# A change to a kernel

A Trainium2 kernel in raw Bass. Each change is traced through the code before it is run; then its result is given, and at the end why.

## The inputs

From the reference program:

~~~python
kernel_name = 'mk_seq_postln_d2_jaxref_r8_47fc44'
~~~

The reference program's inputs, by name, type and shape:

~~~text
L0_attn_hidden_states: float32 [4, 256, 256]
L0_attn_Wq: float32 [3072, 256]
L0_attn_Wk: float32 [3072, 256]
L0_attn_Wv: float32 [2048, 256]
L0_attn_Wo: float32 [256, 2048]
L0_ffn_W1: float32 [1024, 256]
L0_ffn_W2: float32 [256, 1024]
L0_ffn_W3: float32 [1024, 256]
L1_attn_norm1_w: float32 [256]
L1_attn_wq: float32 [256, 128]
L1_attn_wk: float32 [256, 128]
L1_attn_wv: float32 [256, 256]
L1_attn_w_ig: float32 [256, 8]
L1_attn_b_ig: float32 [8]
L1_attn_w_fg: float32 [256, 8]
L1_attn_b_fg: float32 [8]
L1_attn_w_og: float32 [256, 256]
L1_attn_mh_w: float32 [256]
L1_attn_w_out: float32 [256, 256]
L1_attn_norm2_w: float32 [256]
L1_attn_w_gate: float32 [256, 1024]
L1_attn_w_up: float32 [256, 1024]
L1_attn_w_down: float32 [1024, 256]
L1_ffn_w_gate: int8 [256, 1024]
L1_ffn_w_up: int8 [256, 1024]
L1_ffn_w_down: int8 [1024, 256]
L1_ffn_s_gate: float32 [1024]
L1_ffn_s_up: float32 [1024]
L1_ffn_s_down: float32 [256]
~~~

## The kernel

This version passes the check below. Parts that the changes do not touch are left out, as marked.

~~~python
import math
import numpy as np
import concourse.bass as bass
from concourse import mybir
from contextlib import ExitStack
F32 = mybir.dt.float32
F32R = mybir.dt.float32r
I8 = mybir.dt.int8
ACT = mybir.ActivationFunctionType
ALU = mybir.AluOpType
AX = mybir.AxisListType
P = 128
B, S, D = 4, 256, 256
TOK = B * S
KT = D // P
TT = S // P
H, DN, DR, DV = 16, 128, 64, 128
HG = 4
NG = H // HG
SLOTS = NG * B
PIECE = 512
GP = 10
RING = 5
FF = 1024
FT = FF // P
SCALE = 1.0 / math.sqrt(DN)
LN_EPS = 1e-5
def attention(nc, keep, x_tok, x_T, w_att, w_ffn0, w2_raw, rope, ident_d, had_d):
    xTh, xTl, WBh, WBl, xres, ident = (keep[k] for k in ("xTh", "xTl", "WBh", "WBl", "xres", "ident"))
    QKh, QKl = keep["QKh"], keep["QKl"]
    rope_f = keep["stage"][:, 0:4 * PIECE].rearrange("p (a n) -> p a n", n=PIECE)
    with ExitStack() as ctx:
# ... lines 33 to 36 left out
        def sem(name):
            return ctx.enter_context(nc.semaphore(name))
# ... lines 39 to 44 left out
        rot_l = sb("rot_l", [P, 2, 2, S], F32R)
# ... lines 46 to 49 left out
        raw = sb("raw", [P, RING, PIECE], F32)
        WOh, WOl = sb("WOh", [P, 2, PIECE], F32R), sb("WOl", [P, 2, PIECE], F32R)
        w2t = sb("w2t", [P, FT, D], F32)
# ... lines 53 to 65 left out
        scr_q = nc.dram_tensor("scr_q", (2, 4, 32, HG, S), F32).ap()
        scr_k = nc.dram_tensor("scr_k", (2, 4, 32, HG, S), F32).ap()
        SC = [pb(f"SC{i}", [P, TT, S]) for i in range(2)]
        PT = pb("PT", [P, TT, S])
# ... lines 70 to 76 stand in the diff
        x_hi = sem("x_hi")
        x_split = sem("x_split")
        raw_in = [sem(f"raw_in{i}") for i in range(RING)]
# ... lines 80 to 85 stand in the diff
        rope_sum = sem("rope_sum")
        rope_hi = sem("rope_hi")
        rope_lo = sem("rope_lo")
        spill_q = sem("spill_q")
        spill_k = sem("spill_k")
        stack_q = sem("stack_q")
        stack_k = sem("stack_k")
        scores_ready = sem("scores_ready")
        rmax_ready = sem("rmax_ready")
        nmax_ready = sem("nmax_ready")
        exp_ready = sem("exp_ready")
        rinv_ready = sem("rinv_ready")
        probs_ready = sem("probs_ready")
# ... lines 99 to 118 left out
        def weights(i, hi):
            return (WBh if hi else WBl)[:, i, :] if i < 8 else (WOh if hi else WOl)[:, i - 8, :]
        place, spare, butterflies = list(range(FT)), FT, []
        for step in (1, 2, 4):
            for i in range(FT):
                if not i & step:
# ... lines 125 to 131 stand in the diff
        def w2_tile(i):
            return w2t[:, i, :] if i < FT else keep["stage"][:, 4 * PIECE:4 * PIECE + D]
        def w_down(hi, i):
            return (QKh if hi else QKl)[:, 0, i, :]
        def x_chunk(hi, c):
            return (xTh if hi else xTl)[:, :, c * S:(c + 1) * S]
        block = ctx.enter_context(nc.Block())
        @block.sync
        def _(sp):
            def spill(s, k, i):
                scr, spilled = ((scr_q, spill_q), (scr_k, spill_k))[i]
                for part, src, done in ((0, rot_h, rope_hi), (1, rot_l, rope_lo)):
                    sp.wait_ge(done, 2 * s + i + 1)
                    for half in range(2):
                        sp.dma_start(scr[k % 2, 2 * part + half].rearrange("p j n -> j p n"),
# ... lines 147 to 153 stand in the diff
                sp.wait_ge(spill_k, 64 * (s + 1))
                for dst, r in ((K2, 0), (K3, 2)):
                    for half in range(2):
                        sp.dma_start(dst[64 * half:64 * half + 64, par, :, :].bitcast(F32),
                                     scr_k[par, r:r + 2].rearrange("r p j n -> (r p) j n")).then_inc(stack_k, 16)
            def load_x(b):
                sp.dma_start(x_raw[:, b, :, :], x_T.rearrange("(t p) (b n) -> b p t n", p=P, b=B)[b]).then_inc(x_in[b], 16)
            def load_first(i):
                sp.dma_start(raw[:, i, :], w_att[0, :, i, :]).then_inc(raw_in[i], 16)
            load_x(0)
            load_first(0)
            load_first(1)
            sp.dma_start(tables[:, :, :, :], rope).then_inc(tab_in, 16)
            for i in range(2, RING):
# ... lines 168 to 170 left out
            for i in range(RING):
                sp.wait_ge(w_split, i + 1)
                sp.dma_start(raw[:, i, :], w_att[0, :, RING + i, :]).then_inc(raw_in[i], 16)
                if i == 1:
                    spill(0, 0, 0)
                if i == 3:
                    spill(0, 0, 1)
# ... lines 178 to 220 stand in the diff
                n = len(lhs)
                for i, ((ah, al), (bh, bl)) in enumerate(zip(lhs, rhs)):
                    pe.matmul(out, ah, bh, start=(i == 0), stop=False)
# ... lines 224 to 255 stand in the diff
                                 [(WBh[:, 6 + t, :], WBl[:, 6 + t, :]) for t in range(KT)])
                last.then_inc(piece_ready, 1)
            def scores(s, k, j):
                u, par, bank = 4 * s + j, k % 2, SC[j % 2]
                if j == 0:
                    pe.wait_ge(stack_q, 16 * (s + 1))
                    pe.wait_ge(stack_k, 64 * (s + 1))
                pe.wait_ge(part_split, 6 * s + j + 1)
                if k > 0 or j >= 2:
                    pe.wait_ge(exp_ready, u - 1)
                for t in range(TT):
                    q, keys = slice(t * P, (t + 1) * P), slice(S, 2 * S)
                    out = bank[:, t, :]
                    pe.matmul(out, QKh[:, par, j, q], QKh[:, par, j, keys], start=True, stop=False)
                    pe.matmul(out, QKh[:, par, j, q], QKl[:, par, j, keys], start=False, stop=False)
                    pe.matmul(out, QKl[:, par, j, q], QKh[:, par, j, keys], start=False, stop=False)
                    pe.matmul(out, Q2[:, par, j, q], K2[:, par, j, :], start=False, stop=False)
                    last = pe.matmul(out, Q2[:, par, j, q], K3[:, par, j, :], start=False, stop=True)
                last.then_inc(scores_ready, 1)
# ... lines 275 to 283 left out
            def values(u, s, k, j, first):
                if j == 0:
                    pe.wait_ge(part_split, 6 * s + 6)
# ... lines 287 to 289 left out
                heads = slice(j * DV, (j + 1) * DV)
                last = three(O[:, 0:S], [(Vh[:, k % 2, t, heads], Vl[:, k % 2, t, heads]) for t in range(TT)],
                             [(PTh[:, j % 2, t, :], PTl[:, j % 2, t, :]) for t in range(TT)])
                last.then_inc(head_ready, 1)
            def output(s, k, first):
                if k % 4 == 0:
                    pe.wait_ge(w_split, GP * ((s // 4 if isinstance(s, int) else group[0]) + 1))
# ... lines 297 to 299 left out
                for t in range(TT):
                    rows = slice(t * P, (t + 1) * P)
                    last = three(OUT[:, t, :], [(OTh[:, k % 2, j, rows], OTl[:, k % 2, j, rows]) for j in range(HG)],
# ... lines 303 to 305 left out
            def tail(q):
                bank = PJ[q % 3]
                if q < 3:
                    pe.wait_ge(part_split, 6 * SLOTS)
# ... lines 310 to 317 left out
                else:
                    pe.wait_ge(x_new, q - 3)
                    for f in range(KT):
                        for t in range(TT):
                            last = pe.transpose(bank[:, f * S + t * P:f * S + (t + 1) * P],
                                                xres[:, TT * (q - 4) + t, f * P:(f + 1) * P], ident[:, :])
                last.then_inc(tail_ready, 1)
            def emit(s, k):
# ... lines 326 to 336 stand in the diff
                    if j == 3 and k > 0:
                        output(s - 1, k - 1, first=(k == 1))
                    if k > 0 or j >= 2:
                        back = (s, k) if j >= 2 else (s - 1, k - 1)
                        values(u - 2, *back, (j - 2) % 4, first=(k == 0 and j == 2))
                    if k == 15:
# ... lines 343 to 350 stand in the diff
                group[0] = g + 1
                for k in range(2, 6):
                    emit(4 * g + k, k)
            for s in (14, 15):
                emit(s, s)
            last_u = 4 * SLOTS - 1
            turn_probs(last_u, 3, False)
            values(last_u - 1, SLOTS - 1, 15, 2, False)
            values(last_u, SLOTS - 1, 15, 3, False)
            tail(6)
            output(SLOTS - 1, 15, False)
        def part_dst(k, p, hi):
            if p < 6:
                return (QKh if hi else QKl)[:, k % 2, p - 2, :]
# ... lines 365 to 372 stand in the diff
                if p < 2:
                    act.wait_ge(rope_sum, 4 * s + 2 * p + 2)
                    if k > 0:
# ... lines 376 to 382 stand in the diff
                for t in range(TT):
                    last = act.activation(probs[:, j % 2, t, :], SC[j % 2][:, t, :], ACT.Exp, scale=SCALE,
                                          bias=nmax[:, j % 2, t:t + 1], accum_out=rsum[:, j % 2, t:t + 1])
# ... lines 386 to 392 left out
            def weight_piece(i, g, free):
                act.wait_ge(*free)
                act.wait_ge(raw_in[i % RING], 32 * g + 16 * (i // RING + 1))
                act.activation(weights(i, True), raw[:, i % RING, :], ACT.Copy).then_inc(w_hi, 1)
            def tail(q):
                act.wait_ge(tail_ready, q + 1)
                if q < 4:
                    act.wait_ge(rope_lo, 2 * SLOTS)
                    act.activation(rope_f[:, q, :], PJ[q % 3][:, :], ACT.Copy)
                    act.activation(w_down(True, q), PJ[q % 3][:, :], ACT.Copy).then_inc(tail_hi, 1)
# ... lines 403 to 409 stand in the diff
                    if k > 0 or j >= 2:
                        act.wait_ge(pT_ready, u - 1)
# ... lines 412 to 428 stand in the diff
                        for q in TAIL[j]:
# ... lines 430 to 436 stand in the diff
            for what, i in START_ACT:
                if what == "x":
                    act.wait_ge(x_in[i], 16)
                    act.activation(x_chunk(True, i), x_raw[:, i, :, :], ACT.Copy).then_inc(x_hi, 1)
# ... lines 441 to 446 stand in the diff
                emit(s, s, 0)
            with act.Fori(0, NG - 1) as g:
                for k in range(2, 6):
                    emit(4 * g + k, k, g + k // 4)
            for s in (14, 15):
                emit(s, s, NG - 1)
            last_u = 4 * SLOTS - 1
            pT(last_u, 3)
            oT(last_u - 1, 15, 2)
            oT(last_u, 15, 3)
            tail(6)
        @block.vector
# ... lines 459 to 465 stand in the diff
                        dve.wait_ge(tab_in, 32)
                    bank = PJ[BANK[p]][:, :].rearrange("p (c n) -> p c n", c=2)
                    for f in range(2):
                        table = tables[:, p, f:f + 1, :].broadcast_to([P, 2, S])
                        last = dve.tensor_tensor(rope_f[:, f, :].rearrange("p (c n) -> p c n", c=2), bank, table,
                                                 ALU.mult)
                    last.then_inc(rope_prod, 1)
                else:
                    dve.wait_ge(part_hi, 6 * s + p - 1)
                    dve.tensor_tensor(part_dst(k, p, False), PJ[BANK[p]][:, :],
                                      part_dst(k, p, True).bitcast(F32), ALU.subtract).then_inc(part_split, 1)
            def row_max(u, j):
                dve.wait_ge(scores_ready, u + 1)
# ... lines 479 to 497 left out
            def accumulate(s, k):
# ... lines 499 to 503 left out
                rows = slice(TT * (k % 4), TT * (k % 4) + TT)
# ... lines 505 to 519 left out
            def split_batch(c):
                dve.wait_ge(tail_hi, 5 + c)
                dve.tensor_tensor(x_chunk(False, c), PJ[(4 + c) % 3][:, :].rearrange("p (t n) -> p t n", t=KT),
                                  x_chunk(True, c).bitcast(F32), ALU.subtract).then_inc(xt_split, 1)
            def emit(s, k):
                for j in range(HG):
# ... lines 526 to 531 stand in the diff
                    if j == ACC_STEP and k > 1:
                        accumulate(s - 2, k - 2)
                    normalise(u, j)
                    if k > 0 or j >= 1:
# ... lines 536 to 541 stand in the diff
                    if k > 0 or j >= 2:
                        oT(u - 2, k if j >= 2 else k - 1, (j - 2) % 4)
                    if k == 15:
                        if j == 0:
                            norm_stats(0)
                        for q in TAIL[j]:
                            if q >= 4:
                                split_batch(q - 4)
                        if j == 1:
                            norm_apply(0)
                            norm_stats(1)
                        if j == 2:
                            norm_apply(1)
            dve.memset(mhalf[:, :], -0.5).then_inc(mh_set, 1)
            for what, i in START_DVE:
                if what == "x":
                    dve.wait_ge(x_hi, i + 1)
                    dve.tensor_tensor(x_chunk(False, i), x_raw[:, i, :, :], x_chunk(True, i).bitcast(F32),
                                      ALU.subtract).then_inc(x_split, 1)
                elif what == "w":
# ... lines 562 to 567 stand in the diff
                emit(s, s)
            with dve.Fori(0, NG - 1) as g:
                for k in range(2, 6):
                    emit(4 * g + k, k)
            for s in (14, 15):
                emit(s, s)
            last_u = 4 * SLOTS - 1
# ... lines 575 to 583 left out
        def _(pool):
            def rotate(s, k, p):
                pool.wait_ge(rope_prod, 2 * s + p + 1)
                if k > 0:
                    pool.wait_ge(rope_lo, 2 * s + p - 1)
# ... lines 589 to 616 stand in the diff
                for i in range(12 * s, 12 * s + 12):
                    dst, a, b, op = butterflies[i]
                    if i:
                        pool.wait_ge(tiles_done, i)
                    pool.tensor_tensor(w2_tile(dst), w2_tile(a), w2_tile(b), op).then_inc(tiles_done, 1)
            with pool.Fori(0, NG - 1) as g:
                for k in range(2, 6):
                    emit(4 * g + k, k, g + (k // 4))
            for s in (14, 15):
                emit(s, s, 3)
            pool.wait_ge(mh_set, 1)
            def split_down(q):
                pool.wait_ge(tail_hi, q + 1)
                pool.tensor_tensor(w_down(False, q), rope_f[:, q, :], w_down(True, q).bitcast(F32),
# ... lines 631 to 644 left out
HM, DQ, DH = 8, 16, 32
# ... lines 646 to 653 left out
def layers(nc, keep, wl_d, wg_d, bg_d, cols_d, mask_d, wm_d, w8_d, sdown_d, out_d):
    xTh, xTl, WBh, WBl, xres, ident, stage, QKh, QKl = (
        keep[k] for k in ("xTh", "xTl", "WBh", "WBl", "xres", "ident", "stage", "QKh", "QKl"))
    with ExitStack() as ctx:
# ... lines 658 to 661 left out
        def sem(name):
            return ctx.enter_context(nc.semaphore(name))
# ... lines 664 to 667 left out
        WI = sb("WI", [P, 12, PIECE], F32R)
        gate_w = WI[:, :, :].rearrange("p a n -> p (a n)")[:, 12 * PIECE - 4 * KT * WIDE:]
        WGh, WGl = (gate_w[:, i * 2 * KT * WIDE:(i + 1) * 2 * KT * WIDE].rearrange("p (t g n) -> p t g n", t=KT, g=2)
                    for i in range(2))
        raw = sb("raw2", [P, RING, PIECE])
        raw8_words = raw[:, 0:3, :].rearrange("p a n -> p (a n)").bitcast(mybir.dt.int32)
        raw8 = raw8_words.bitcast(I8).rearrange("p (a n) -> p a n", n=PIECE)
        x1 = sb("x1", [P, B * TT, D])
# ... lines 676 to 701 left out
        wg_f = stage1[:, 0:2 * KT * WIDE].rearrange("p (t g n) -> p t g n", t=KT, g=2)
        A = [a[:, :].rearrange("p (h n) -> p h n", h=HM) for a in (stage, stage1)]
        og_v = x1[:, :, :].rearrange("p (c t) d -> p c t d", c=B)
        scr_m = nc.dram_tensor("scr_m", (B, 32, S), F32).ap()
        UG = [pb(f"UG{i}") for i in range(4)]
        OUTS = pb("OUTS", (P, 2, 512))
# ... lines 708 to 718 left out
        wm_in = [sem(f"l_wm_in{i}") for i in range(RING)]
        ffn_sems = [{n: sem(f"f{i}_{n}") for n in ("up", "silu", "gated", "f_hi", "f_lo", "down")} for i in range(3)]
        xh_v = xTh[:, :, :].rearrange("p t (c n) -> p t c n", c=B)
        xl_v = xTl[:, :, :].rearrange("p t (c n) -> p t c n", c=B)
        res_v = xres[:, :, :].rearrange("p (c t) d -> p c t d", c=B)
        x1_v = x1[:, :, :].rearrange("p (c t) d -> p c t d", c=B)
        def settle(eng, *values):
            for v in values:
                if not isinstance(v, int):
# ... lines 728 to 782 left out
        def pe_T(pe, k, c):
# ... lines 784 to 786 left out
            elif k == 3:
# ... lines 788 to 790 left out
            if not (isinstance(n, int) and n == 0):
                pe.wait_ge(s_["xt_split"], n)
            for f in range(KT):
                for t in range(TT):
                    src = xs[:, t, f * P:(f + 1) * P] if k else res_v[:, c, t, f * P:(f + 1) * P]
                    last = pe.transpose(TB[:, f * S + t * P:f * S + (t + 1) * P], src, ident[:, :])
            last.then_inc(s_["xt_ready"], 1)
        W_COL = {1: C_N1, 2: C_N2}
        def act_hi(act, k, c):
# ... lines 800 to 802 left out
            tb = TB[:, :].rearrange("p (t n) -> p t n", t=KT)
            if k in W_COL:
                for f in range(KT):
# ... lines 806 to 810 left out
        def dve_lo(dve, k, c):
            n = N_T[k] + c
            dve.wait_ge(s_["xt_hi"], n + 1)
            tb = TB[:, :].rearrange("p (t n) -> p t n", t=KT)
            if k in W_COL:
                for f in range(KT):
# ... lines 817 to 822 left out
        T_STEP = {0: 5, 1: 6, 3: 5, 4: FT}
        AFTER = {0: 1, 1: 3, 2: 4}
        BEFORE = {0: 0, 1: 2, 2: 3}
        def w_up(kind, t, ht, which, hi=True):
            piece, at = 4 * t + ht // 2, (ht % 2) * 2 * P + which * P
            src = WI if kind == 2 else WBh if hi else WBl
            return src[:, piece, at:at + P]
        def w_down(kind, ht, hi=True):
            if kind == 2:
                return WI[:, FT + ht // 2, (ht % 2) * D:(ht % 2 + 1) * D]
            return (WDh if hi else WDl)[:, ht, :]
        def chunks(eng, kind, step, hook, first_hook=None):
            def chunk(c, first):
                for ht in range(FT):
# ... lines 837 to 842 left out
            with eng.Fori(1, B) as c:
                chunk(c, False)
        def ffn_pe(pe, kind, first_hook=None):
            q = ffn_sems[kind]
            def up(c, ht, first):
                if ht == 0 and not (first and kind == 0):
                    pe.wait_ge(s_["xt_split"], 1 if kind == 0 else N_T[BEFORE[kind]] + c + 1)
                if not (first and ht < 4):
                    pe.wait_ge(q["gated"], FT * c + ht - 3)
                for which in range(2):
                    out = UG[ht % 4][:, which * S:(which + 1) * S]
                    for t in range(KT):
                        wh = w_up(kind, t, ht, which)
                        pe.matmul(out, wh, xh_v[:, t, c, :], start=(t == 0), stop=False)
                        last = pe.matmul(out, wh, xl_v[:, t, c, :], start=False, stop=(kind == 2 and t == KT - 1))
                        if kind != 2:
                            last = pe.matmul(out, w_up(kind, t, ht, which, False), xh_v[:, t, c, :],
                                             start=False, stop=(t == KT - 1))
                last.then_inc(q["up"], 1)
            def down(c, ht, first):
                if ht == 1:
                    down(c, 0, first)
                pe.wait_ge(q["f_lo"], FT * c + ht + 1)
                if ht == 0 and not (first and kind == 0):
                    if kind == 2 and not first:
                        pe.wait_ge(s_["scaled"], c)
                    elif kind == 1 and first:
# ... lines 870 to 872 left out
                for t in range(TT):
                    rows = slice(t * P, (t + 1) * P)
                    out = OUTS[:, t, 0:D]
                    pe.matmul(out, fh[:, ht, rows], w_down(kind, ht), start=(ht == 0), stop=False)
                    last = pe.matmul(out, fl[:, ht, rows], w_down(kind, ht), start=False,
                                     stop=(kind == 2 and ht == FT - 1))
                    if kind != 2:
                        last = pe.matmul(out, fh[:, ht, rows], w_down(kind, ht, False), start=False,
                                         stop=(ht == FT - 1))
                last.then_inc(q["down"], 1)
            def step(c, ht, first):
# ... lines 884 to 886 left out
                elif ht < LAG and not first:
                    down(c - 1, ht + FT - LAG, False)
# ... lines 889 to 896 left out
            for ht in range(FT - LAG, FT):
                down(B - 1, ht, False)
        def ffn_act(act, kind, first_hook=None):
            q = ffn_sems[kind]
            def silu(c, ht, first):
                act.wait_ge(q["up"], FT * c + ht + 1)
                if not (first and ht < 2):
                    act.wait_ge(q["gated"], FT * c + ht - 1)
                scale = cols[:, C_SG + ht:C_SG + ht + 1] if kind == 2 else 1.0
                act.activation(ga[:, ht % 2, 0:S], UG[ht % 4][:, 0:S], ACT.Silu, scale=scale).then_inc(q["silu"], 1)
            def hi(c, ht):
                act.wait_ge(q["gated"], FT * c + ht + 1)
                act.activation(fh[:, ht, :], gb[:, ht % 2, 0:S], ACT.Copy).then_inc(q["f_hi"], 1)
            def step(c, ht, first):
# ... lines 911 to 913 left out
                elif not first:
                    hi(c - 1, FT - 1)
# ... lines 916 to 921 left out
            hi(B - 1, FT - 1)
        def add_out(dve, kind, c):
            q = ffn_sems[kind]
            dve.wait_ge(q["down"], FT * (c + 1))
            src = OUTS[:, :, 0:D]
            if kind == 1:
                dve.wait_ge(s_["x1_mid"], B)
            if kind == 2:
                dve.wait_ge(s_["x_added"], N_ADD[4] + c)
                dve.wait_ge(s_["xt_ready"], N_T[3] + B)
                dve.tensor_tensor(xs[:, :, :], src, sdown[:, :].rearrange("p (a d) -> p a d", a=1).broadcast_to([P, TT, D]),
                                  ALU.mult).then_inc(s_["scaled"], 1)
                dve.wait_ge(s_["scaled"], c + 1)
                src = xs[:, :, :]
            dve.tensor_tensor(res_v[:, c, :, :], src, res_v[:, c, :, :], ALU.add).then_inc(s_["x_added"], 1)
        def ffn_dve(dve, kind, first_hook=None):
            q = ffn_sems[kind]
            def gate(c, ht, first):
                dve.wait_ge(q["silu"], FT * c + ht + 1)
                if not (first and ht < 2):
                    dve.wait_ge(q["f_lo"], FT * c + ht - 1)
# ... lines 943 to 948 left out
            def lo(c, ht):
                dve.wait_ge(q["f_hi"], FT * c + ht + 1)
                dve.tensor_tensor(fl[:, ht, :], gb[:, ht % 2, 0:S], fh[:, ht, :].bitcast(F32),
                                  ALU.subtract).then_inc(q["f_lo"], 1)
            def step(c, ht, first):
# ... lines 954 to 956 left out
                elif not first:
                    lo(c - 1, FT - 1)
            chunks(dve, kind, step, lambda k, c, ht: dve_hook(dve, k, c, ht), first_hook)
            lo(B - 1, FT - 1)
# ... lines 961 to 968 left out
        def mlp_place(i, hi):
            if i < FT:
                return (WBh if hi else WBl)[:, i, :]
            at = slice(2 * (i - FT), 2 * (i - FT) + 2)
            return (WDh if hi else WDl)[:, at, :].rearrange("p a d -> p (a d)")
# ... lines 974 to 985 left out
        def ffn_pool(pool, kind, extra=None):
# ... lines 987 to 993 left out
            with pool.Fori(1, B) as c:
# ... lines 995 to 999 left out
        def _(sp):
# ... lines 1001 to 1004 left out
            sp.dma_start(stage1[:, 0:2 * KT * WIDE], wg_d).then_inc(s_["wg_in"], 16)
            sp.dma_start(raw[:, :, :], wl_d).then_inc(s_["wl_in"], 16)
            for i in range(RING):
                sp.wait_ge(s_["wl_split"], i + 1)
                sp.dma_start(raw[:, i, :], wm_d[:, i, :]).then_inc(wm_in[i], 16)
            def m_rows(c):
                if c > 1:
                    sp.wait_ge(s_["e_ready"], HM * (c - 1))
                src = scr_m[c:c + 1, 0:HM, :]
                sp.dma_start(A[c % 2][:, :, 0:S], src.broadcast_to([P, HM, S])).then_inc(a_in[c % 2], 16)
                sp.dma_start(A[c % 2][:, :, S:S + P], src[:, :, P:S].broadcast_to([P, HM, P])).then_inc(a_in[c % 2], 16)
            def more(lo_, hi_):
                for i in range(lo_, hi_):
                    sp.wait_ge(s_["wm_split"], i - RING + 1)
                    sp.wait_ge(wm_in[i % RING], 16 * (i // RING))
                    sp.dma_start(raw[:, i % RING, :], wm_d[:, i, :]).then_inc(wm_in[i % RING], 16)
# ... lines 1021 to 1025 left out
            more(RING, 10)
# ... lines 1027 to 1031 left out
            with sp.Fori(0, B) as c:
# ... lines 1033 to 1036 left out
        def _(pe):
            ffn_pe(pe, 0)
            def six(out, lhs, rhs):
                for t in range(KT):
                    pe.matmul(out, lhs[t][0], rhs[t][0], start=(t == 0), stop=False)
                    pe.matmul(out, lhs[t][0], rhs[t][1], start=False, stop=False)
                    last = pe.matmul(out, lhs[t][1], rhs[t][0], start=False, stop=(t == KT - 1))
                return last
            def x_parts(c):
                return [(xh_v[:, t, c, :], xl_v[:, t, c, :]) for t in range(KT)]
            def project_gates(c):
# ... lines 1048 to 1051 left out
                w = slice(96 - 32 * c, 96 - 32 * c + P)
                for n, out in enumerate(gate_sums):
                    for i in range(3 * KT):
                        t, (a, b) = i // 3, ((WGh, xh_v), (WGh, xl_v), (WGl, xh_v))[i % 3]
                        last = pe.matmul(out, a[:, t, n, w], b[:, t, c, :], start=(c == 0 and i == 0),
                                         stop=(c == B - 1 and i == 3 * KT - 1))
                last.then_inc(s_["gates_ready"], 1)
            def project(c):
                if c == 0:
                    pe.wait_ge(s_["wl_split"], LP - 1)
                for i in range(2):
                    if c:
                        pe.wait_ge(s_["qk_split"], 2 * c - 1 + i)
                    for n in range(2):
                        w = slice((2 * i + n) * P, (2 * i + n + 1) * P)
                        last = six(UG[i][:, n * S:(n + 1) * S], [(WLh[:, t, w], WLl[:, t, w]) for t in range(KT)],
                                   x_parts(c))
                    last.then_inc(s_["qk_ready"], 1)
                for t in range(TT):
                    if c:
                        pe.wait_ge(s_["og_ready"], 2 * (c - 1) + t + 1)
                    rows = slice(t * P, (t + 1) * P)
                    six(UG[2 + t][:, :], [(xh_v[:, f, c, rows], xl_v[:, f, c, rows]) for f in range(KT)],
                        [(WLh[:, 2 + f, :], WLl[:, 2 + f, :]) for f in range(KT)]).then_inc(s_["vog_ready"], 1)
            def rows_T():
                pe.wait_ge(s_["nm_ready"], 1)
                for i, row in enumerate((gr, nm)):
                    for t in range(TT):
                        at = (2 * i + t) * P
                        last = pe.transpose(X[:, at:at + P], row[:, t * P:(t + 1) * P], ident[:, :])
                last.then_inc(s_["rows_ready"], 1)
            def scores(c, h):
                r, n = slice(32 * (h % 4), 32 * (h % 4) + 32), (h // 4) * S
# ... lines 1085 to 1089 left out
                for keys, q, out in ((n, slice(n, n + S), bank[:, 0:S]), (n + P, slice(n + P, n + S), bank[:, S:S + P])):
# ... lines 1091 to 1111 left out
            def heads_T(c):
# ... lines 1113 to 1117 left out
                for f in range(KT):
# ... lines 1119 to 1122 left out
            def project_out(c):
# ... lines 1124 to 1126 left out
                for t in range(TT):
                    rows = slice(t * P, (t + 1) * P)
                    last = six(X[:, t * D:(t + 1) * D], [(hTh[:, f, rows], hTl[:, f, rows]) for f in range(KT)],
                               [(WLh[:, 4, f * D:(f + 1) * D], WLl[:, 4, f * D:(f + 1) * D]) for f in range(KT)])
# ... lines 1131 to 1147 left out
            project(0)
# ... lines 1149 to 1152 left out
            for c in range(1, B):
                project(c)
# ... lines 1155 to 1171 left out
        def _(act):
# ... lines 1173 to 1201 left out
            def decay(c, h):
# ... lines 1203 to 1206 left out
                e, a, at = ga[:, h % 2, :], A[c % 2], 32 * c + h
                act.activation(e[:, 0:S], a[:, h, 0:S], ACT.Exp, scale=-1.0, bias=gcol[:, 0, at:at + 1])
                act.activation(e[:, S:S + P], a[:, h, S:S + P], ACT.Exp, scale=-1.0,
                               bias=gcol[:, 1, at:at + 1]).then_inc(s_["e_ready"], 1)
# ... lines 1211 to 1231 left out
            def hoT(c):
# ... lines 1233 to 1235 left out
                for f in range(KT):
# ... lines 1237 to 1239 left out
            def mlp_hi(lo_, hi_):
                for i in range(lo_, hi_):
                    act.wait_ge(wm_in[i % RING], 16 * (i // RING + 1))
                    if i == 0:
                        act.wait_ge(ffn_sems[0]["down"], FT * B)
                    act.activation(mlp_place(i, True), raw[:, i % RING, :], ACT.Copy).then_inc(s_["wm_hi"], 1)
# ... lines 1246 to 1293 left out
        def _(dve):
# ... lines 1295 to 1358 left out
            def hoT(c):
                dve.wait_ge(s_["hoT_hi"], c + 1)
                for f in range(KT):
# ... lines 1362 to 1420 left out
        def _(pool):
# ... lines 1422 to 1450 left out
            def split_mlp(lo_, hi_):
                for i in range(lo_, hi_):
                    pool.wait_ge(s_["wm_hi"], i + 1)
                    pool.tensor_tensor(mlp_place(i, False), raw[:, i % RING, :], mlp_place(i, True).bitcast(F32),
# ... lines 1455 to 1473 left out
def _layout(i):
# ... lines 1475 to 1479 left out
    w_att = np.empty((NG, P, GP, PIECE), f)
    for g in range(NG):
        rot = [W[H * DN:].reshape(H, 2, DR // 2, D)[HG * g:HG * g + HG, half].reshape(P, D)
               for W in (Wq, Wk) for half in range(2)]
        w_att[g, :, 0:2] = by_kt(np.concatenate(rot).T)
        for pair in range(2):
            h = HG * g + 2 * pair
            w_att[g, :, 2 + 2 * pair:4 + 2 * pair] = by_kt(
                np.concatenate([W[n * DN:(n + 1) * DN] for n in (h, h + 1) for W in (Wq, Wk)]).T)
        w_att[g, :, 6:8] = by_kt(Wv[g * PIECE:(g + 1) * PIECE].T)
        w_att[g, :, 8:10] = Wo[:, g * PIECE:(g + 1) * PIECE].T.reshape(2, 2, P, D).transpose(2, 0, 1, 3).reshape(P, 2, PIECE)
    def gate_up(gate, up):
        both = np.stack([gate.reshape(D, FT, P), up.reshape(D, FT, P)], 2)
        return both.reshape(KT, P, 4, PIECE).transpose(1, 0, 2, 3).reshape(P, 8, PIECE)
# ... lines 1494 to 1515 left out
    return {
        "x_tok": x, "x_T": x.T, "w_att": w_att,
        "w_ffn0": gate_up(i["L0_ffn_W1"].T, i["L0_ffn_W3"].T), "w2_raw": down(i["L0_ffn_W2"].T),
# ... lines 1519 to 1529 left out
def build(nc, out_d, x_tok, x_T, w_att, w_ffn0, w2_raw, rope, ident_d, had_d, **later):
    with ExitStack() as ctx:
        def sb(name, shape, dt):
            return ctx.enter_context(nc.sbuf_tensor(name, shape, dt))
        keep = {
            "xTh": sb("xTh", [P, KT, TOK], F32R), "xTl": sb("xTl", [P, KT, TOK], F32R),
            "WBh": sb("WBh", [P, FT, PIECE], F32R), "WBl": sb("WBl", [P, FT, PIECE], F32R),
# ... lines 1537 to 1540 left out
        attention(nc, keep, x_tok, x_T, w_att, w_ffn0, w2_raw, rope, ident_d, had_d)
# ... lines 1542 to 1553 left out
~~~

## The check

Each version is built for the chip and then run in the instruction-level simulator with its race detector on. The run must end, and the outputs must be finite and agree with the reference within bounds. A version can fail by a data race, a semaphore race, a deadlock, NaN or inf, wrong values, a read of memory that it has not written, or a refusal by the build. The simulator fills memory that was never written with NaN and refuses most reads of bytes that still belong to an earlier tile. The race detector takes semaphore waits and drains, with what follows from them, as order. Queue order serves between TensorE's matmuls and transposes, except in the row-tile case below; on another engine it does not order a compute instruction's write after an earlier compute instruction's read, whatever the distance. It also counts as data races, when nothing orders them, two engines on one PSUM bank and 32-partition quadrant, reads included; two matmuls from different row tiles of one tiling mode into one bank and quadrant; and two Pool instructions in which different Q7 cores both read or both write the same 16 partitions, the cores being counted from each operand's start partition. A wait on an engine's compute instruction covers its earlier compute instructions. Most reads of SBUF or PSUM bytes last written under another tensor's name are refused, padding included.

## Change 1, to the kernel above

~~~diff
--- before.py
+++ after.py
@@ -70,7 +70,7 @@
         O = pb("O", [P, 2 * S])
         PJ = [pb(f"PJ{i}", [P, 2 * S]) for i in range(3)]
         OUT = pb("OUT", [P, TT, D])
-        BANK = [0, 1, 2, 0, 1, 2, 0, 1]
+        BANK = [1, 2, 0, 1, 2, 0, 0, 1]
         x_in = [sem(f"x_in{b}") for b in range(B)]
         tab_in = sem("tab_in")
         res_in = sem("res_in")
@@ -80,6 +80,7 @@
         w_hi = sem("w_hi")
         w_split = sem("w_split")
         piece_ready = sem("piece_ready")
+        rope_ready = sem("rope_ready")
         part_hi = sem("part_hi")
         part_split = sem("part_split")
         rope_prod = sem("rope_prod")
@@ -125,7 +126,8 @@
                     a, b = place[i], place[i + step]
                     butterflies += [(spare, a, b, ALU.add), (b, a, b, ALU.subtract)]
                     place[i], spare = spare, a
-        ORDER = [([0, 1], [2]), ([3], [4]), ([5], [6]), ([7], [])]
+        ORDER = [([2], [3]), ([4], [5]), ([], []), ([6], [7])]
+        ROPE_STEP = 2
         EARLY_MAX = (0, 1, 2)
         ACC_STEP = 1
         TAIL = [(0, 1), (2,), (3, 4), (5,)]
@@ -147,7 +149,8 @@
                                      src[:, i, half, :].bitcast(F32)).then_inc(spilled, 16)
             def fill(s, k):
                 par = k % 2
-                sp.wait_ge(piece_ready, 8 * s + 2)
+                if k > 1:
+                    sp.wait_ge(scores_ready, 4 * (s - 1))
                 sp.wait_ge(spill_q, 64 * (s + 1))
                 sp.dma_start(Q2[:, par, :, :].bitcast(F32),
                              scr_q[par].rearrange("r p j n -> (r p) j n")).then_inc(stack_q, 16)
@@ -178,43 +181,40 @@
             fill(0, 0)
             load_x(2)
             load_x(3)
+            spill(1, 1, 0)
+            spill(1, 1, 1)
+            fill(1, 1)
             sp.dma_start(had, had_d).then_inc(w2_in, 16)
             sp.dma_start(xres[:, :, :], x_tok.rearrange("(t p) d -> p t d", p=P)).then_inc(res_in, 16)
-            def emit(s, k):
-                group_end = k % 4 == 2
-                last_group = k == 14
+            def emit(s, k, g):
+                last_group = k == 13 or k == 14
+                pieces = FT if last_group else GP
                 def load(i):
-                    src = w_ffn0[:, i, :] if last_group else w_att_next(i)
+                    src = w_ffn0[:, i, :] if last_group else w_att[g + 1, :, i, :]
                     sp.dma_start(raw[:, i % RING, :], src).then_inc(raw_in[i % RING], 16)
-                def w_att_next(i):
-                    return w_att[turn[0] + 1, :, i, :]
-                pieces = FT if last_group else GP
-                if group_end:
+                if k % 4 == 1:
                     for i in range(RING):
-                        sp.wait_ge(w_split, GP * (turn[0] + 1) - RING + i + 1)
+                        sp.wait_ge(w_split, GP * (g + 1) - RING + i + 1)
                         sp.wait_ge(raw_in[i], 32)
                         load(i)
-                if k < 15:
-                    spill(s + 1, k + 1, 0)
-                    spill(s + 1, k + 1, 1)
-                    fill(s + 1, k + 1)
-                if group_end:
+                if k < 14:
+                    spill(s + 2, k + 2, 0)
+                    spill(s + 2, k + 2, 1)
+                    fill(s + 2, k + 2)
+                if k % 4 == 2:
                     for i in range(RING, pieces):
-                        sp.wait_ge(w_split, GP * (turn[0] + 1) + i - RING + 1)
+                        sp.wait_ge(w_split, GP * (g + 1) + i - RING + 1)
                         sp.wait_ge(raw_in[i % RING], 48)
                         load(i)
             sp.wait_ge(x_split, B)
             sp.dma_start(w2t[:, :, :].rearrange("p (a b) d -> p a (b d)", b=2), w2_raw).then_inc(w2_in, 16)
-            turn = [0]
             for s in (0, 1):
-                emit(s, s)
-            with sp.Fori(0, NG - 1) as g:
-                turn[0] = g
+                emit(s, s, 0)
+            with sp.Fori(0, NG - 2) as g:
                 for k in range(2, 6):
-                    emit(4 * g + k, k)
-            turn[0] = NG - 1
-            for s in (14, 15):
-                emit(s, s)
+                    emit(4 * g + k, k, g + k // 4)
+            for s in range(10, SLOTS):
+                emit(s, s, s // 4)
         @block.tensor
         def _(pe):
             def three(out, lhs, rhs):
@@ -224,32 +224,51 @@
                     pe.matmul(out, ah, bl, start=False, stop=False)
                     last = pe.matmul(out, al, bh, start=False, stop=(i == n - 1))
                 return last
+            def project(out, p, toks):
+                for c in range(2):
+                    w = slice((2 * (p % 2) + c) * P, (2 * (p % 2) + c + 1) * P)
+                    at = 2 * (p // 2)
+                    last = three(out[:, c * S:(c + 1) * S], [(WBh[:, at + t, w], WBl[:, at + t, w]) for t in range(KT)],
+                                 [(xTh[:, t, toks], xTl[:, t, toks]) for t in range(KT)])
+                return last
+            def rope_piece(s, k, p):
+                b = k % 4
+                if p == 0:
+                    pe.wait_ge(x_split, b + 1)
+                    if b == 0:
+                        pe.wait_ge(w_split, GP * (s // 4 if isinstance(s, int) else group[0]) + 2)
+                if k == 1 and p == 0:
+                    pe.wait_ge(part_split, 6)
+                elif k:
+                    pe.wait_ge(part_split, 6 * (s - 1) + 2 + p)
+                project(PJ[BANK[p]], p, slice(b * S, b * S + S)).then_inc(rope_ready, 1)
+            def bank_free(s, k, p):
+                if p == 2 and k:
+                    pe.wait_ge(part_split, 6 * s - 1)
+                if p == 3:
+                    if k < 2:
+                        pe.wait_ge(rope_prod, 2 * s + 1)
+                    else:
+                        pe.wait_ge(part_split, 6 * s)
+                if p == 4:
+                    pe.wait_ge(rope_prod, 2 * s + 2)
+                if p == 5:
+                    pe.wait_ge(part_split, 6 * s + 1)
+                if p == 6:
+                    pe.wait_ge(part_split, 6 * s + 4)
+                if p == 7:
+                    if k in (0, 15):
+                        pe.wait_ge(part_split, 6 * s + 2)
+                    else:
+                        pe.wait_ge(rope_prod, 2 * s + 3)
             def piece(s, k, p):
                 b = k % 4
                 out = PJ[BANK[p]]
-                toks = slice(b * S, b * S + S)
-                if p == 0:
-                    pe.wait_ge(x_split, b + 1)
-                if k and p < 3:
-                    pe.wait_ge(part_split, 6 * s - [1, 0, 2][p])
-                if p in (3, 4):
-                    pe.wait_ge(rope_prod, 2 * s + p - 2)
-                if p > 4:
-                    pe.wait_ge(part_split, 6 * s + p - 4)
+                bank_free(s, k, p)
                 if b == 0 and p % 2 == 0:
                     pe.wait_ge(w_split, GP * (s // 4 if isinstance(s, int) else group[0]) + 2 + p)
-                if p < 2:
-                    for c in range(2):
-                        w = slice((2 * p + c) * P, (2 * p + c + 1) * P)
-                        last = three(out[:, c * S:(c + 1) * S], [(WBh[:, t, w], WBl[:, t, w]) for t in range(KT)],
-                                     [(xTh[:, t, toks], xTl[:, t, toks]) for t in range(KT)])
-                elif p < 6:
-                    j = p - 2
-                    for c in range(2):
-                        w = slice((2 * (j % 2) + c) * P, (2 * (j % 2) + c + 1) * P)
-                        at = 2 + 2 * (j // 2)
-                        last = three(out[:, c * S:(c + 1) * S], [(WBh[:, at + t, w], WBl[:, at + t, w]) for t in range(KT)],
-                                     [(xTh[:, t, toks], xTl[:, t, toks]) for t in range(KT)])
+                if p < 6:
+                    last = project(out, p, slice(b * S, b * S + S))
                 else:
                     rows = slice(b * S + (p - 6) * P, b * S + (p - 5) * P)
                     last = three(out[:, :], [(xTh[:, t, rows], xTl[:, t, rows]) for t in range(KT)],
@@ -326,11 +345,15 @@
                 for j in range(HG):
                     u = 4 * s + j
                     scores(s, k, j)
+                    if j == ROPE_STEP and k < 14:
+                        rope_piece(s + 2, k + 2, 0)
                     if k < 15:
                         for p in ORDER[j][0]:
                             piece(s + 1, k + 1, p)
                     if k > 0 or j >= 1:
                         turn_probs(u - 1, (j - 1) % 4, first=(k == 0 and j == 1))
+                    if j == ROPE_STEP and k < 14:
+                        rope_piece(s + 2, k + 2, 1)
                     if k < 15:
                         for p in ORDER[j][1]:
                             piece(s + 1, k + 1, p)
@@ -343,8 +366,12 @@
                         for q in TAIL[j]:
                             tail(q)
             group = [0]
-            for p in range(8):
+            for p in range(2):
+                rope_piece(0, 0, p)
+            for p in range(2, 8):
                 piece(0, 0, p)
+            for p in range(2):
+                rope_piece(1, 1, p)
             for s in (0, 1):
                 emit(s, s)
             with pe.Fori(0, NG - 1) as g:
@@ -365,8 +392,8 @@
             return (Vh if hi else Vl)[:, k % 2, p - 6, :]
         def plan(text):
             return [(word[0], int(word[1:])) for word in text.split()]
-        START_ACT = plan("x0 w0 w1 w2 w3 p0 w4 p2 w5 p1 w6 p3 w7 p4 p5 p6 x1 p7 w8 w9 x2 x3")
-        START_DVE = plan("x0 w0 w1 p0 w2 w3 p1 w4 p2 w5 w6 p3 w7 p4 p5 p6 x1 p7 w8 w9 x2 x3")
+        START_ACT = plan("x0 w0 w1 w2 w3 p0 w4 p2 w5 p1 w6 p3 w7 p4 p5 p6 x1 p7 r0 r1 w8 w9 x2 x3")
+        START_DVE = plan("x0 w0 w1 p0 w2 w3 p1 w4 p2 w5 w6 p3 w7 p4 p5 p6 x1 p7 r0 r1 w8 w9 x2 x3")
         @block.scalar
         def _(act):
             def part(s, k, p):
@@ -376,7 +403,7 @@
                         act.wait_ge(spill_k if p else spill_q, 64 * s)
                     act.activation(rot_h[:, p, :, :], rope_f[:, 2 + p, :], ACT.Copy).then_inc(rope_hi, 1)
                 else:
-                    act.wait_ge(piece_ready, 8 * s + p + 1)
+                    act.wait_ge(piece_ready, 6 * s + p - 1)
                     act.activation(part_dst(k, p, True), PJ[BANK[p]][:, :], ACT.Copy).then_inc(part_hi, 1)
             def exps(u, j):
                 act.wait_ge(nmax_ready, u + 1)
@@ -403,7 +430,7 @@
                 else:
                     act.activation(x_chunk(True, q - 4), PJ[q % 3][:, :].rearrange("p (t n) -> p t n", t=KT),
                                    ACT.Copy).then_inc(tail_hi, 1)
-            REPLACED = [(), (0, 1), (2, 3), (4, 5, 6, 7)]
+            REPLACED = [(0, 1), (2, 3), (4, 5), (6, 7)]
             def emit(s, k, g):
                 for j in range(HG):
                     u = 4 * s + j
@@ -412,17 +439,16 @@
                     exps(u, j)
                     if k < 15:
                         for p in ORDER[j][0]:
-                            if p >= 2:
-                                part(s + 1, k + 1, p)
+                            part(s + 1, k + 1, p)
+                    if j == ROPE_STEP + 1 and k < 14:
+                        part(s + 2, k + 2, 0)
                     if k > 0 or j >= 1:
                         pT(u - 1, (j - 1) % 4)
                     if k < 15:
-                        if j == 0:
-                            part(s + 1, k + 1, 0)
-                        if j == 1:
-                            part(s + 1, k + 1, 1)
                         for p in ORDER[j][1]:
                             part(s + 1, k + 1, p)
+                    if j == ROPE_STEP + 1 and k < 14:
+                        part(s + 2, k + 2, 1)
                     if k > 0 or j >= 2:
                         oT(u - 2, k if j >= 2 else k - 1, (j - 2) % 4)
                     if k == 15:
@@ -430,7 +456,10 @@
                             tail(q)
                     if k % 4 == 2:
                         for i in REPLACED[j]:
-                            weight_piece(i, g + 1, (piece_ready, 8 * (s + 1) + i - i % 2 + 2))
+                            if i < 2:
+                                weight_piece(i, g + 1, (rope_ready, 2 * (s + 1) + 2))
+                            else:
+                                weight_piece(i, g + 1, (piece_ready, 6 * (s + 1) + i - i % 2))
                     if k == 5 and j == 0:
                         for i in (8, 9):
                             weight_piece(i, g, (out_ready, s - 1))
@@ -441,6 +470,8 @@
                 elif what == "w":
                     act.wait_ge(raw_in[i % RING], 16 * (i // RING + 1))
                     act.activation(weights(i, True), raw[:, i % RING, :], ACT.Copy).then_inc(w_hi, 1)
+                elif what == "r":
+                    part(1, 1, i)
                 else:
                     part(0, 0, i)
             for s in (0, 1):
@@ -459,7 +490,7 @@
         def _(dve):
             def part(s, k, p):
                 if p < 2:
-                    dve.wait_ge(piece_ready, 8 * s + p + 1)
+                    dve.wait_ge(rope_ready, 2 * s + p + 1)
                     if k > 0 or p:
                         dve.wait_ge(rope_sum, 4 * s + 2 * p)
                     else:
@@ -526,6 +557,8 @@
                     u = 4 * s + j
                     if not (j and j - 1 in EARLY_MAX):
                         row_max(u, j)
+                    if j == ROPE_STEP and k < 14:
+                        part(s + 2, k + 2, 0)
                     if k < 15:
                         for p in ORDER[j][0]:
                             part(s + 1, k + 1, p)
@@ -536,6 +569,8 @@
                         pT(u - 1, (j - 1) % 4)
                     if j in EARLY_MAX:
                         row_max(u + 1, j + 1)
+                    if j == ROPE_STEP and k < 14:
+                        part(s + 2, k + 2, 1)
                     if k < 15:
                         for p in ORDER[j][1]:
                             part(s + 1, k + 1, p)
@@ -562,6 +597,8 @@
                     dve.wait_ge(w_hi, i + 1)
                     dve.tensor_tensor(weights(i, False), raw[:, i % RING, :], weights(i, True).bitcast(F32),
                                       ALU.subtract).then_inc(w_split, 1)
+                elif what == "r":
+                    part(1, 1, i)
                 else:
                     part(0, 0, i)
             for s in (0, 1):
@@ -589,28 +626,43 @@
                 c, sn, y = rope_f[:, 0, :], rope_f[:, 1, :], rope_f[:, 2 + p, :]
                 pool.tensor_tensor(y[:, 0:S], c[:, 0:S], sn[:, S:2 * S], ALU.subtract).then_inc(rope_sum, 1)
                 pool.tensor_tensor(y[:, S:2 * S], c[:, S:2 * S], sn[:, 0:S], ALU.add).then_inc(rope_sum, 1)
+            def split_rope(s, k, p):
                 pool.wait_ge(rope_hi, 2 * s + p + 1)
                 pool.wait_ge(rope_sum, 4 * s + 2 * p + 2)
                 if k > 0:
                     pool.wait_ge(spill_k if p else spill_q, 64 * s)
-                pool.tensor_tensor(rot_l[:, p, :, :], y.rearrange("p (c n) -> p c n", c=2),
+                pool.tensor_tensor(rot_l[:, p, :, :], rope_f[:, 2 + p, :].rearrange("p (c n) -> p c n", c=2),
                                    rot_h[:, p, :, :].bitcast(F32), ALU.subtract).then_inc(rope_lo, 1)
             def split_piece(n, i):
                 pool.wait_ge(w_hi, n + 1)
                 pool.tensor_tensor(weights(i, False), raw[:, i % RING, :], weights(i, True).bitcast(F32),
                                    ALU.subtract).then_inc(w_split, 1)
             def emit(s, k, g):
-                if k < 15:
-                    rotate(s + 1, k + 1, 0)
-                    rotate(s + 1, k + 1, 1)
-                if k % 4 == 2:
-                    for i in range(8):
-                        split_piece(GP * (g + 1) + i, i)
                 if k == 5:
                     for i in (8, 9):
                         split_piece(GP * g + i, i)
-            rotate(0, 0, 0)
-            rotate(0, 0, 1)
+                if k % 4 == 2:
+                    for i in range(4):
+                        split_piece(GP * (g + 1) + i, i)
+                if k < 14:
+                    for p in range(2):
+                        rotate(s + 2, k + 2, p)
+                if k % 4 == 2:
+                    for i in (4, 5):
+                        split_piece(GP * (g + 1) + i, i)
+                if k < 14:
+                    for p in range(2):
+                        split_rope(s + 2, k + 2, p)
+                if k % 4 == 2:
+                    for i in (6, 7):
+                        split_piece(GP * (g + 1) + i, i)
+            for p in range(2):
+                rotate(0, 0, p)
+                split_rope(0, 0, p)
+            for p in range(2):
+                rotate(1, 1, p)
+            for p in range(2):
+                split_rope(1, 1, p)
             pool.wait_ge(w2_in, 32)
             for s in (0, 1):
                 emit(s, s, 0)
~~~

### Trace

1. The hunks in order.
- BANK becomes [1,2,0,1,2,0,0,1], remapping PJ0..PJ2.
- Semaphore `rope_ready` is new.
- ORDER and `ROPE_STEP = 2` move pieces 0 and 1 two slots ahead.
- `fill` swaps its `piece_ready` wait for `scores_ready` when k > 1.
- The SP preamble adds spill and fill of slot 1. SP `emit` loads raw[0..4] at k%4==1, spills and fills slot s+2, then loads pieces 5 and up at k%4==2.
- PE gains `project`, `rope_piece` and `bank_free`.
- START plans gain r0 and r1.
- ACT counts pieces by 6 and changes REPLACED.
- DVE parts wait on `rope_ready`.
- Pool splits `rotate` into `rotate` and `split_rope` and interleaves them with `split_piece`.

2. Banks. Does any PE write reach a bank still being read? In steady state rope p0 of slot n goes to PJ1, whose last user is piece 3 of n-1. The wait is `6 * (s - 1) + 2 + p`, which is parts 2 and 3 of that slot. Rope p1 goes to PJ2, last used by piece 4, and waits for +3. Slot 1 p0 follows piece 7 of slot 0 and waits for 6. Piece 2 (PJ0) waits for 6s-1, which is part 6 of s-1. Piece 3 waits for 6s after piece 7, or for `rope_prod` 2s+1 in slots 0 and 1. Piece 4 waits for `rope_prod` 2s+2, piece 5 for 6s+1 and piece 6 for 6s+4. Piece 7 follows rope p0 of s+1 and waits for 2s+3; for k = 0 and 15 it waits for part 3 at 6s+2. Each wait names the previous user, and DVE's part waits for ACT's `part_hi`, so both readers are covered.

3. Projection operands. `at = 2 * (p // 2)` gives 0, 2, 4 for pairs (0,1), (2,3), (4,5), the same as the removed branches. The x wait moved to rope p0, which precedes every piece of that slot on PE. Slot 1 waits for `x_split` 2, satisfied by x1 before r0.

4. Weight replacement. At slot 2, ACT replaces 0,1 after `rope_ready` 2*3+2 = 8, the ropes of slot 3. Pieces 2,3 wait for `piece_ready` 18+2, after pieces 2,3 of slot 3. Pieces 4,5 wait for 22 and 6,7 for 24. All are correct releases with six increments per slot. At slot 14 the rope wait is 32, the total of 16 slots.

5. Rope buffers. DVE products wait for `rope_sum` 4s+2p before overwriting rope_f[0..1]. `rotate` waits for `rope_lo` 2s+p-1, which is `split_rope` of the same p one slot earlier, and that in turn waited for `rope_hi`. The y rows are released properly. rot_h and rot_l wait for spill counts of 64*s, also met.

6. DRAM scratch. Spill 2 reuses the parity of fill 0. It waits for `rope_hi` 5, hence for PE's rope of slot 2, issued after scores(0), which waited on both stack semaphores. Ordered.

7. Stack semaphores. The removed `piece_ready` wait put fill(s+1) after PE had waited for fill(s). Now fill(1) has no such wait: spill(1) needs only ropes of slot 1, which PE issues before scores(0). So fill(0) and fill(1) can be in flight together on `stack_q` and `stack_k`. The waits for 16 and 64 in scores(0) might then be met partly by fill(1). The Trainium skill's DMA page says exactly this: two in-flight DMAs on one semaphore can satisfy a wait before the first has landed. The printed lines do not close this. It is a genuine semaphore-race candidate.

8. SP loops. Can the raw loads keep up? Slot 1 (k%4==1) loads group 1 pieces 0..4 after `w_split` 6..10. raw_in[0] has then received 16 (piece 0), 32 (piece 5) and 48 (group 1, piece 0). At slot 2, k=2, SP runs:
`spill(s + 2, k + 2, 0)`, `spill(s + 2, k + 2, 1)`, `fill(s + 2, k + 2)`, and only then `for i in range(RING, pieces)`.
So piece 5 of group 1, the DMA that raises raw_in[0] to 64, is issued after spill(4,4,·).

9. What does spill(4,4,0) need? `sp.wait_ge(done, 2 * s + i + 1)` is `rope_hi` >= 9, then `rope_lo` >= 9. Slots 0..3 supply exactly eight of each. The ninth must come from slot 4, which Pool and ACT handle in emit(2).

10. Pool in emit(2,2,0): `split_piece` 10..13, rotate(4,·), then `for i in (4, 5)`, then `split_rope`. The split of piece 5 waits for `w_hi` >= 16. `rope_lo` 9 is incremented only after it in Pool's order.

11. ACT in emit(2,2): REPLACED[2] = (4,5) runs at j=2. weight_piece(5, 1, ...) executes `act.wait_ge(raw_in[0], 32 * 1 + 16 * 2)`, that is 64. part(4,4,0), the ninth `rope_hi`, stands at `j == ROPE_STEP + 1`, which is j=3, after that wait.

12. The cycle: SP waits for `rope_hi` 9. ACT cannot reach part(4,4,0) because it waits for raw_in[0] = 64. SP would issue that load only after the spills. Pool is stopped as well, since `w_hi` 16 never comes, so `rope_lo` 9 would fail too. Could another load raise raw_in[0]? The preamble loads are load_first(0) and RING+0, the omitted loop lines start at i = 2, and SP `emit` has only the two load loops. Nothing else printed supplies it. The old SP spilled slot s+1 = 3 here, whose ropes used group 0 weights, and old Pool did its rotations before any split; that slack is gone.

13. Is slot 2 reached? The slot 2 and 3 ropes use group 0 weights, and emit(0) and emit(1) on Pool contain no group 1 splits. At slot 1, SP's waits for `w_split` 10 are met by START w9. Pieces 0..4 of group 1 arrive, so ACT gets to piece 5 and stops there.

14. Weighing. The cycle of steps 8 to 12 holds on every schedule, because each wait has a single producer behind the other in program order. The stack semaphore overlap of step 7 comes earlier in program order, but a mixed count depends on timing, or on how the detector treats two DMAs of one queue. The forecast is that the run stops in slot 2 with SP, ACT and Pool waiting on each other, the semaphore race being the main alternative.

Verdict before the run: it deadlocks (chance of passing: 3 in 100).

### Result

The version failed with a semaphore race.

~~~text
SemaphoreRace: SP (I-105) increments semaphore 125:stack_q from 16 to 32 and is not ordered after PE (I-653)'s wait for it >= 16, which can be met by SP (I-84) (incremented it to 16) and also by this update: on hardware the wait may pass after either.
~~~

## Trying a fix

Step 7 found it: I-105 is the `stack_q` DMA of fill(1, 1), I-84 that of fill(0, 0), I-653 the wait in scores(0). Each `fill` must wait for its predecessor's full `stack_q` and `stack_k` counts. The cycle of steps 8 to 12 needs pieces 5 and up loaded before the spills.

~~~diff
--- before.py
+++ after.py
@@ -150,4 +150,7 @@
             def fill(s, k):
                 par = k % 2
+                if k > 0:
+                    sp.wait_ge(stack_q, 16 * s)
+                    sp.wait_ge(stack_k, 64 * s)
                 if k > 1:
                     sp.wait_ge(scores_ready, 4 * (s - 1))
@@ -198,8 +201,4 @@
                         sp.wait_ge(raw_in[i], 32)
                         load(i)
-                if k < 14:
-                    spill(s + 2, k + 2, 0)
-                    spill(s + 2, k + 2, 1)
-                    fill(s + 2, k + 2)
                 if k % 4 == 2:
                     for i in range(RING, pieces):
@@ -207,4 +206,8 @@
                         sp.wait_ge(raw_in[i % RING], 48)
                         load(i)
+                if k < 14:
+                    spill(s + 2, k + 2, 0)
+                    spill(s + 2, k + 2, 1)
+                    fill(s + 2, k + 2)
             sp.wait_ge(x_split, B)
             sp.dma_start(w2t[:, :, :].rearrange("p (a b) d -> p a (b d)", b=2), w2_raw).then_inc(w2_in, 16)
~~~

Every later fill's increments now follow those that PE's wait counted. In slot 2 the last moved load waits for `w_split` 15, the split of piece 4, which needs the ropes of slot 4 but neither their spill nor piece 5, so the cycle opens. The counts of `rope_hi`, `rope_lo` and the spills stay as they were. The risk is a further ordering fault in the reshuffled banks or in lines left out. Chance of passing: 85 in 100.

The patched version passed the check.

The pass confirms both hunks together; the patched version was not run on a chip. The added waits cure the race and give up the overlap of successive fills' DMAs. That each `fill` "must" wait for its predecessor is false: waiting for a score of slot s - 1 would also serve. Nor did the cycle need "pieces 5 and up" first: piece 5 alone breaks it. No run tested the load hunk alone.

## Why change 1 failed

The rule is the check's: for a wait for at least a count, an increment that it did not count is safe when ordered after that wait, or after the increments that it counted.

Before the change, `sp.wait_ge(piece_ready, 8 * s + 2)` gave the first of these. For fill(1) it meant 10, and PE issued those pieces only after scores(0) had passed its stack waits at j = 0.

A chip can be harmed: the Trainium skill's DMA page states that two DMAs in flight on one semaphore can fill a wait before the first has landed. Whether the timing occurs here was not run.

The trace in hindsight. Step 14 went wrong. Step 7 had found the exact pair, but step 14 demoted it because "a mixed count depends on timing". That assumed the checker needs a bad interleaving. The check takes semaphore waits and drains, with what follows from them, as order, and nothing printed orders fill(1) after scores(0)'s wait or after fill(0)'s increments, so the report was due already around slot 0. The cycle of steps 8 to 12 needs slot 2, so it is met later.

Step 7 also stopped at slot 1. `scores_ready, 4 * (s - 1)` at s = 2 gives 4, which does not cover PE's wait for 32 in scores(1). Step 6's argument for "Ordered" rests on the two stack waits in scores(0), so that argument does not hold while increments of fill(1) can help to meet them.

The cycle itself recounts correctly: raw_in[0] must reach 64 for piece 5, whose load stood behind `rope_hi` 9. No run reached it, so it is likely rather than shown. The patched version does not have it, because its loads of pieces 5 and up now stand before `spill(s + 2, k + 2, 0)`.

To carry over. When a DMA producer is moved a slot earlier or loses a wait, check for each semaphore it shares that its next increment is ordered after the consumer's previous wait, or after the increments which that wait counted. Treat the lack of both orders as a likely failure of this checker, whatever the timing, and rank it by how early it is met.
